# A change to a kernel

A Trainium2 kernel in Tile for eight cores. Each change is traced through the code before it is run; then its result is given, and at the end why.

## The inputs

From the reference program:

~~~python
kernel_name = 'mk_decoder_preln_d1_seqx_r4_e0f460'
~~~

The reference program's inputs, by name, type and shape, before any split over the cores:

~~~text
x: bfloat16 [16, 256, 512]
ctx_2048: bfloat16 [16, 256, 512]
L0_attn_q_w: bfloat16 [512, 512]
L0_attn_q_b: bfloat16 [512]
L0_attn_k_w: bfloat16 [512, 512]
L0_attn_k_b: bfloat16 [512]
L0_attn_v_w: bfloat16 [512, 512]
L0_attn_v_b: bfloat16 [512]
L0_attn_o_w: bfloat16 [512, 512]
L0_attn_o_b: bfloat16 [512]
L0_xattn_ssm_kernel: bfloat16 [32, 512]
L0_xattn_D: bfloat16 [32]
L0_ffn_w_gate_up: bfloat16 [2816, 512]
L0_ffn_w_down: bfloat16 [512, 1408]
~~~

## The kernel

This version passes the check below. Lines that stand in the diff are not repeated here, as marked.

~~~python
import concourse.bass as bass
import concourse.tile as tile
from concourse import mybir
from concourse.masks import make_identity
BF = mybir.dt.bfloat16
F16 = mybir.dt.float16
F32 = mybir.dt.float32
AF = mybir.ActivationFunctionType
OP = mybir.AluOpType
AX = mybir.AxisListType
ALL8 = ("core_a", "core_b", "hbm")
GROUPS = [list(range(8))]
SCALE = 1.0 / 32**0.5
LN_EPS = 1e-5
Q_EPS = 1e-8
QMAX = 127.0
MAGIC32 = 12582912.0
MAGIC16 = 1536.0
KS = 64.0
WS = 64.0
def input_shard_spec():
    return {
        "x": (ALL8, None, None),
        "ctx_2048": (ALL8, None, None),
        "L0_ffn_w_gate_up": (ALL8, None),
        "L0_ffn_w_down": (ALL8, None),
    }
def win(ap, off, dims):
    return bass.AP(ap.tensor, ap.offset + off, [list(ap.ap[0])] + [list(d) for d in dims])
def kernel(tc, ins, outs):
    nc = tc.nc
    V, A, G, T, S = nc.vector, nc.scalar, nc.gpsimd, nc.tensor, nc.sync
    x_d, c_d = ins["x"], ins["ctx_2048"]
    out = outs[0]
    from contextlib import ExitStack
    with ExitStack() as top:
        cp = top.enter_context(tc.sbuf_pool(name="const", bufs=1))
# ... lines 38 to 86 stand in the diff
            r = wk.tile([128, 1], F32, name=name, bufs=4)
            G.tensor_tensor(r[:], ve[:], nhalf[:], OP.pow)
            return r
        def ln_stats(src, nm):
            st = wk.tile([128, 6], F32, name="bst")
            V.bn_stats(st[:], src)
# ... lines 93 to 371 stand in the diff
                for kc in range(4):
                    T.matmul(pg[:], lhsT=xqT[:, kc, :], rhs=W1[:, rr, kc * 352 : kc * 352 + 352], start=(kc == 0), stop=(kc == 3))
# ... lines 374 to 407 stand in the diff
~~~

## The check

Each version is built for the chip and then run in the instruction-level simulator with its race detector on. The run must end, and the outputs must be finite and agree with the reference within bounds. A version can fail by a data race, a semaphore race, a deadlock, NaN or inf, wrong values, a read of memory that it has not written, or a refusal by the build. The simulator fills memory that was never written with NaN and refuses most reads of bytes that still belong to an earlier tile. Tile gives a tile its slot at its first write; tiles of one tag take their slots in the order in which the code first writes them, while other ready work may be reordered; a deadlock over slots is found when the kernel is built. The race detector takes semaphore waits and drains, with what follows from them, as order. Queue order serves between TensorE's matmuls and transposes, except in the row-tile case below; on another engine it does not order a compute instruction's write after an earlier compute instruction's read, whatever the distance. It also counts as data races, when nothing orders them, two engines on one PSUM bank and 32-partition quadrant, reads included; two matmuls from different row tiles of one tiling mode into one bank and quadrant; and two Pool instructions in which different Q7 cores both read or both write the same 16 partitions, the cores being counted from each operand's start partition. A wait on an engine's compute instruction covers its earlier compute instructions. Most reads of SBUF or PSUM bytes last written under another tensor's name are refused, padding included.

## Change 1, to the kernel above

~~~diff
--- before.py
+++ after.py
@@ -38,49 +38,24 @@
         wk = top.enter_context(tc.sbuf_pool(name="work", bufs=2))
         ps = top.enter_context(tc.psum_pool(name="ps", bufs=4))
         dp = top.enter_context(tc.tile_pool(name="dr", bufs=1, space=bass.MemoryType.DRAM))
-        xs = [cp.tile([128, 512], BF, name=f"xs{t}") for t in range(4)]
-        for t in range(4):
-            S.dma_start(out=xs[t][:], in_=x_d[t // 2, (t % 2) * 128 : (t % 2) * 128 + 128, :])
-        kpad = cp.tile([32, 640], F16, name="kpad")
-        kraw = cp.tile([32, 512], BF, name="kraw")
-        dcol = cp.tile([32, 1], F32, name="dcol")
-        A.dma_start(out=kraw[:], in_=ins["L0_xattn_ssm_kernel"][:, :])
-        G.dma_start(out=dcol[:], in_=ins["L0_xattn_D"][:].unsqueeze(1))
-        WT = {n: cp.tile([128, 4, 512], BF, name=f"wt_{n}") for n in "qkvo"}
         W1 = cp.tile([128, 8, 1408], F16, name="W1")
         W2 = cp.tile([128, 8, 704], BF, name="W2")
-        Y8 = cp.tile([128, 2, 2, 64, 64], F16, name="Y8")
+        WTo = cp.tile([128, 4, 512], BF, name="WTo")
         x1 = [cp.tile([128, 512], F32, name=f"x1_{t}") for t in range(4)]
+        mts = [cp.tile([128, 128], BF, name=f"mt{t}") for t in range(4)]
         ident = cp.tile([128, 128], BF, name="ident")
         ident16 = cp.tile([128, 128], F16, name="ident16")
-        make_identity(nc, ident[:])
-        V.tensor_copy(ident16[:], ident[:])
-        mask = cp.tile([128, 128], BF, name="mask")
-        G.memset(mask[:], 0.0)
-        G.affine_select(out=mask[:], in_=mask[:], pattern=[[-1, 128]], compare_op=OP.is_ge,
-                        fill=-1e30, base=0, channel_multiplier=1)
-        maskT = cp.tile([128, 128], BF, name="maskT")
-        G.memset(maskT[:], 0.0)
-        G.affine_select(out=maskT[:], in_=maskT[:], pattern=[[1, 128]], compare_op=OP.is_ge,
-                        fill=-1e30, base=0, channel_multiplier=-1)
-        E0 = cp.tile([128, 128], BF, name="E0")
-        V.memset(E0[:], 0.0)
-        V.memset(E0[0:1, :], 1.0)
+        MB = cp.tile([128, 4, 128], BF, name="MB")
+        MTB = cp.tile([128, 4, 128], BF, name="MTB")
         Egc = cp.tile([128, 4], BF, name="Egc")
         Eg = cp.tile([128, 4, 128], BF, name="Eg")
-        with nc.allow_low_precision("0/1 values"):
-            V.tensor_reduce(out=Egc[:], in_=ident[:].rearrange("p (r g) -> p g r", r=4)[:, 0:4, :],
-                            axis=AX.X, op=OP.add)
-        V.tensor_copy(Eg[:], Egc[:].unsqueeze(2).broadcast_to([128, 4, 128]))
         nhalf = cp.tile([128, 1], F32, name="nhalf")
-        V.memset(nhalf[:], -0.5)
+        m1536 = cp.tile([128, 1], F32, name="m1536")
+        p1536 = cp.tile([128, 1], F32, name="p1536")
         qb = cp.tile([128, 4], BF, name="qb")
         kb = cp.tile([128, 4], BF, name="kb")
-        vbz = cp.tile([128, 4, 128], BF, name="vbz")
-        crow = cp.tile([128, 512], F16, name="crow")
-        obz = cp.tile([128, 512], BF, name="obz")
-        V.memset(vbz[:], 0.0)
-        V.memset(obz[:], 0.0)
+        qbs = cp.tile([128, 4], F32, name="qbs")
+        kbs = cp.tile([128, 4], F32, name="kbs")
         def rstd(mv, name):
             ve = wk.tile([128, 1], F32, name="ve")
             G.tensor_scalar(ve[:], mv[:, 1:2], LN_EPS, None, OP.add)
@@ -93,279 +68,318 @@
             mv = wk.tile([128, 2], F32, name=f"mv{nm}", bufs=4)
             V.bn_aggr(mv[:], st[:])
             return mv, rstd(mv, f"r{nm}")
-        with ExitStack() as att:
-            ap_ = att.enter_context(tc.sbuf_pool(name="att", bufs=1))
-            xT = ap_.tile([128, 4, 512], F16, name="xT")
-            qT = ap_.tile([128, 4, 512], F16, name="qT")
-            kT = ap_.tile([128, 4, 512], F16, name="kT")
-            Vg = ap_.tile([128, 4, 16, 33], F16, name="Vg")
-            kv = [ap_.tile([128, 2, 64, 40], F16, name=f"kv{h}") for h in range(2)]
-            with ExitStack() as early:
-                ep = early.enter_context(tc.sbuf_pool(name="early", bufs=1))
-                wn = {}
-                for n, eng in (("q", S), ("k", A), ("v", S)):
-                    wn[n] = ep.tile([128, 4, 512], BF, name=f"wn_{n}")
-                    eng.dma_start(out=wn[n][:], in_=ins[f"L0_attn_{n}_w"][:, :].rearrange("(m p) d -> p m d", p=128))
-                cx = [ep.tile([128, 512], BF, name=f"cx{t}") for t in range(4)]
-                for t in range(4):
-                    S.dma_start(out=cx[t][:], in_=c_d[t // 2, (t % 2) * 128 : (t % 2) * 128 + 128, :])
-                A.dma_start(out=qb[:], in_=ins["L0_attn_q_b"][:].rearrange("(m p) -> p m", p=128))
-                A.dma_start(out=kb[:], in_=ins["L0_attn_k_b"][:].rearrange("(m p) -> p m", p=128))
-                w1n = [ep.tile([128, 512], BF, name=f"w1n{i}") for i in range(3)]
-                for i, n in enumerate((128, 128, 96)):
-                    S.dma_start(out=w1n[i][0:n, :], in_=ins["L0_ffn_w_gate_up"][i * 128 : i * 128 + n, :])
-                w2n = ep.tile([64, 1408], BF, name="w2n")
-                S.dma_start(out=w2n[:], in_=ins["L0_ffn_w_down"][:, :])
-                wn["o"] = ep.tile([128, 4, 512], BF, name="wn_o")
-                S.dma_start(out=wn["o"][:], in_=ins["L0_attn_o_w"][:, :].rearrange("(m p) d -> p m d", p=128))
-                S.dma_start(out=vbz[:, :, 0:1], in_=ins["L0_attn_v_b"][:].rearrange("(m p) -> p m", p=128).unsqueeze(2))
-                S.dma_start(out=obz[0:1, :], in_=ins["L0_attn_o_b"][:].unsqueeze(0))
-                V.memset(kpad[:, 0:128], 0.0)
-                A.mul(kpad[:, 128:640], kraw[:], 1.0 / KS)
-                V.tensor_tensor(dcol[:], kraw[:, 0:1], dcol[:], OP.add)
-                V.tensor_scalar(kpad[:, 128:129], dcol[:], 1.0 / KS, None, OP.mult)
-                ks = dp.tile([32, 640], F16, name="ks")
-                S.dma_start(out=ks[:, :], in_=kpad[:])
-                def transpose4(src, evac):
-                    p = ps.tile([128, 4, 128], F16, name="m")
-                    for c in range(4):
-                        T.transpose(p[:, c, :], src[:, c * 128 : c * 128 + 128], ident16[:])
-                    evac(p)
-                for t in range(4):
-                    mv, r = ln_stats(xs[t][:], "1")
-                    xn = wk.tile([128, 512], F16, name="xn")
-                    V.tensor_scalar(xn[:], xs[t][:], mv[:, 0:1], r[:], OP.subtract, OP.mult)
-                    transpose4(xn, lambda p: V.tensor_copy(xT[:, :, t * 128 : t * 128 + 128], p[:]))
-                def wtrans(n):
-                    for h in range(2):
-                        p = ps.tile([128, 2, 512], BF, name="m")
-                        for k2 in range(2):
-                            for m in range(4):
-                                kc = h * 2 + k2
-                                T.transpose(p[:, k2, m * 128 : m * 128 + 128], wn[n][:, m, kc * 128 : kc * 128 + 128], ident[:])
-                        (A.copy if h else V.tensor_copy)(WT[n][:, h * 2 : h * 2 + 2, :], p[:])
-                qbs = cp.tile([128, 4], F32, name="qbs")
-                kbs = cp.tile([128, 4], F32, name="kbs")
-                V.tensor_scalar(qbs[:], qb[:], SCALE, None, OP.mult)
-                V.tensor_copy(kbs[:], kb[:])
-                V.memset(Vg[:, :, :, 32:33], 1.0)
-                for n in "qkv":
-                    wtrans(n)
+        def transpose4(src, evac):
+            p = ps.tile([128, 4, 128], F16, name="m")
+            for c in range(4):
+                T.transpose(p[:, c, :], src[:, c * 128 : c * 128 + 128], ident16[:])
+            evac(p)
+        ap_ = top.enter_context(tc.sbuf_pool(name="att", bufs=1))
+        qT = ap_.tile([128, 4, 2, 2, 128], F16, name="qT")
+        kT = ap_.tile([128, 4, 2, 2, 128], F16, name="kT")
+        Vg = ap_.tile([128, 4, 16, 33], F16, name="Vg")
+        kv = [ap_.tile([128, 2, 64, 40], F16, name=f"kv{h}") for h in range(2)]
+        Y8 = [ap_.tile([128, 2, 64, 64], F16, name=f"Y8{h}") for h in range(2)]
+        pp = top.enter_context(tc.sbuf_pool(name="pt", bufs=1))
+        def attention(b, half):
+            t = 2 * b + half
+            mt = mts[t]
+            def masked(sb, M, ng, w):
+                for c in range(4):
+                    for r in range(4):
+                        rs = slice(32 * r, 32 * r + 32)
+                        T.matmul(sb[r][:, :, w - 128 + 32 * c : w - 96 + 32 * c], lhsT=M[rs, c, :],
+                                 rhs=ident[rs, rs].unsqueeze(1).broadcast_to([32, ng, 32]),
+                                 start=(c == 0), stop=False, skip_group_check=True)
+            ng = 2 if half else 4
+            w = 128 * (half + 1)
+            for g0 in range(0, 4, ng):
+                sb = [ps.tile([128, ng, w], F32, name="s") for r in range(4)]
+                masked(sb, MB, ng, w)
+                for gi in range(ng):
+                    for r in range(4):
+                        rs = slice(32 * r, 32 * r + 32)
+                        T.matmul(sb[r][:, gi, :].rearrange("p (a k) -> p a k", k=128), lhsT=qT[rs, g0 + gi, half, b, :],
+                                 rhs=kT[rs, g0 + gi, 0 : half + 1, b, :], start=False, stop=(gi == ng - 1), skip_group_check=True)
+                with nc.allow_low_precision("row max rounded to bf16"):
+                    for r in range(4):
+                        V.tensor_reduce(out=mt[:, 32 * r + g0 : 32 * r + g0 + ng], in_=sb[r][:], axis=AX.X, op=OP.max, negate=True)
+            p = ps.tile([128, 128], BF, name="m")
+            T.transpose(p[:], mt[:], ident[:])
+            mT = pp.tile([128, 128], BF, name="mT", bufs=2)
+            V.tensor_copy(mT[:], p[:])
+            P = []
+            for kt in range(half + 1):
+                sb = [ps.tile([128, 4, 128], F32, name="s") for r in range(4)]
+                if kt == half:
+                    masked(sb, MTB, 4, 128)
+                for g in range(4):
+                    for r in range(4):
+                        rs = slice(32 * r, 32 * r + 32)
+                        T.matmul(sb[r][:, g, :], lhsT=kT[rs, g, kt, b, :], rhs=qT[rs, g, half, b, :],
+                                 start=(g == 0 and kt != half), stop=False, skip_group_check=True)
+                    for r in range(4):
+                        rs = slice(32 * r, 32 * r + 32)
+                        T.matmul(sb[r][:, g, :], lhsT=Eg[rs, g, :], rhs=mT[rs, :], start=False, stop=(g == 3), skip_group_check=True)
+                Pt = pp.tile([128, 16, 128], F16, name="P", bufs=3)
+                for r in range(4):
+                    A.activation(Pt[:].rearrange("p (g r) q -> p r g q", r=4)[:, r], sb[r][:], AF.Exp)
+                P.append(Pt)
+            on = pp.tile([128, 16, 32], F16, name="on", bufs=2)
+            for hh in range(2):
+                p = ps.tile([128, 8, 33], F32, name="m")
+                for h8 in range(8):
+                    h = hh * 8 + h8
+                    for kt in range(half + 1):
+                        T.matmul(p[:, h8, :], lhsT=P[kt][:, h, :], rhs=Vg[:, 2 * b + kt, h, :],
+                                 start=(h8 == 0 and kt == 0), stop=(kt == half), skip_group_check=True)
+                rc = pp.tile([128, 8, 1], F32, name="rc", bufs=2)
+                V.reciprocal(rc[:], p[:, :, 32:33])
+                V.tensor_tensor(on[:, hh * 8 : hh * 8 + 8, :], p[:, :, 0:32], rc[:].broadcast_to([128, 8, 32]), OP.mult)
+            oT = pp.tile([128, 4, 128], F16, name="oT", bufs=2)
+            transpose4(on[:].rearrange("p h d -> p (h d)"), lambda p: A.copy(oT[:], p[:]))
+            p = ps.tile([128, 512], F32, name="m")
+            for kc in range(4):
+                T.matmul(p[:], lhsT=oT[:, kc, :], rhs=WTo[:, kc, :], start=(kc == 0), stop=(kc == 3))
+            V.tensor_tensor(x1[t][:], p[:], x1[t][:], OP.add)
+        with ExitStack() as early:
+            ep = early.enter_context(tc.sbuf_pool(name="early", bufs=1))
+            xs = [ep.tile([128, 512], BF, name=f"xs{t}") for t in range(4)]
+            wn = {}
+            def loadw(n, eng):
+                wn[n] = ep.tile([128, 4, 512], BF, name="wn", bufs=3)
+                eng.dma_start(out=wn[n][:], in_=ins[f"L0_attn_{n}_w"][:, :].rearrange("(m p) d -> p m d", p=128))
+            def loadx(t):
+                S.dma_start(out=xs[t][:], in_=x_d[t // 2, (t % 2) * 128 : (t % 2) * 128 + 128, :])
+            loadx(0)
+            loadw("q", A)
+            loadx(2)
+            loadx(1)
+            loadw("k", S)
+            loadx(3)
+            A.dma_start(out=qb[:], in_=ins["L0_attn_q_b"][:].rearrange("(m p) -> p m", p=128))
+            A.dma_start(out=kb[:], in_=ins["L0_attn_k_b"][:].rearrange("(m p) -> p m", p=128))
+            loadw("v", S)
+            kpad = ep.tile([32, 640], F16, name="kpad")
+            kraw = ep.tile([32, 512], BF, name="kraw")
+            dcol = ep.tile([32, 1], F32, name="dcol")
+            S.dma_start(out=kraw[:], in_=ins["L0_xattn_ssm_kernel"][:, :])
+            G.dma_start(out=dcol[:], in_=ins["L0_xattn_D"][:].unsqueeze(1))
+            cx = [ep.tile([128, 512], BF, name=f"cx{t}") for t in range(4)]
+            for t in (0, 2, 1, 3):
+                S.dma_start(out=cx[t][:], in_=c_d[t // 2, (t % 2) * 128 : (t % 2) * 128 + 128, :])
+            w1n = [ep.tile([128, 512], BF, name=f"w1n{i}") for i in range(3)]
+            for i, n in enumerate((128, 128, 96)):
+                S.dma_start(out=w1n[i][0:n, :], in_=ins["L0_ffn_w_gate_up"][i * 128 : i * 128 + n, :])
+            w2n = ep.tile([64, 1408], BF, name="w2n")
+            S.dma_start(out=w2n[:], in_=ins["L0_ffn_w_down"][:, :])
+            vb = ep.tile([128, 4], BF, name="vb")
+            S.dma_start(out=vb[:], in_=ins["L0_attn_v_b"][:].rearrange("(m p) -> p m", p=128))
+            obB = ep.tile([128, 512], BF, name="obB")
+            S.dma_start(out=obB[:], in_=ins["L0_attn_o_b"][:].unsqueeze(0).broadcast_to([128, 512]))
+            loadw("o", S)
+            V.memset(nhalf[:], -0.5)
+            make_identity(nc, ident[:])
+            V.tensor_copy(ident16[:], ident[:])
+            V.memset(m1536[:], -MAGIC16)
+            V.memset(p1536[:], MAGIC16)
+            V.tensor_scalar(qbs[:], qb[:], SCALE, None, OP.mult)
+            V.tensor_copy(kbs[:], kb[:])
+            V.memset(Vg[:, :, :, 32:33], 1.0)
+            for M, sgn in ((MB, 1), (MTB, -1)):
+                G.memset(M[:], 0.0)
+                for r in range(4):
+                    rs = slice(32 * r, 32 * r + 32)
+                    G.affine_select(out=M[rs], in_=M[rs], pattern=[[-32 * sgn, 4], [sgn, 128]], compare_op=OP.is_ge,
+                                    fill=-1e30, base=0, channel_multiplier=-sgn)
+            with nc.allow_low_precision("0/1 values"):
+                V.tensor_reduce(out=Egc[:], in_=ident[:].rearrange("p (r g) -> p g r", r=4)[:, 0:4, :], axis=AX.X, op=OP.add)
+            V.tensor_copy(Eg[:], Egc[:].unsqueeze(2).broadcast_to([128, 4, 128]))
+            for t in range(4):
+                V.memset(mts[t][:], 0.0)
+            xT = ep.tile([128, 4, 2, 2, 128], F16, name="xT")
+            WT = {n: ep.tile([128, 4, 512], BF, name=f"wt_{n}") for n in "qkv"}
+            WT["o"] = WTo
+            def ln1(t):
+                mv, r = ln_stats(xs[t][:], "1")
+                xn = wk.tile([128, 512], F16, name="xn")
+                V.tensor_scalar(xn[:], xs[t][:], mv[:, 0:1], r[:], OP.subtract, OP.mult)
+                transpose4(xn, lambda p: V.tensor_copy(xT[:, :, t % 2, t // 2, :], p[:]))
+            def wtrans(n):
+                for h in range(2):
+                    p = ps.tile([128, 2, 512], BF, name="m")
+                    for k2 in range(2):
+                        for m in range(4):
+                            kc = h * 2 + k2
+                            T.transpose(p[:, k2, m * 128 : m * 128 + 128], wn[n][:, m, kc * 128 : kc * 128 + 128], ident[:])
+                    (A.copy if h else V.tensor_copy)(WT[n][:, h * 2 : h * 2 + 2, :], p[:])
+            def qk(half):
+                for m in range(4):
+                    p = ps.tile([128, 2, 256], F32, name="m")
+                    for i, n in enumerate("qk"):
+                        for kc in range(4):
+                            T.matmul(p[:, i, :], lhsT=WT[n][:, kc, m * 128 : m * 128 + 128],
+                                     rhs=xT[:, kc, half].rearrange("p b t -> p (b t)"), start=(kc == 0), stop=(kc == 3))
+                    A.activation(qT[:, m, half].rearrange("p b t -> p (b t)"), p[:, 0, :], AF.Identity, bias=qbs[:, m : m + 1], scale=SCALE)
+                    V.tensor_scalar(kT[:, m, half].rearrange("p b t -> p (b t)"), p[:, 1, :], kbs[:, m : m + 1], None, OP.add)
+            def vproj(half):
                 for b in range(2):
-                    sl = slice(b * 256, b * 256 + 256)
-                    for m in range(4):
-                        p = ps.tile([128, 2, 256], F32, name="m")
-                        for i, n in enumerate("qk"):
-                            for kc in range(4):
-                                T.matmul(p[:, i, :], lhsT=WT[n][:, kc, m * 128 : m * 128 + 128], rhs=xT[:, kc, sl],
-                                         start=(kc == 0), stop=(kc == 3))
-                        A.activation(qT[:, m, sl], p[:, 0, :], AF.Identity, bias=qbs[:, m : m + 1], scale=SCALE)
-                        V.tensor_scalar(kT[:, m, sl], p[:, 1, :], kbs[:, m : m + 1], None, OP.add)
-                    for t in (2 * b, 2 * b + 1):
-                        p = ps.tile([128, 512], F32, name="m")
-                        for kc in range(4):
-                            T.matmul(p[:], lhsT=xT[:, kc, t * 128 : t * 128 + 128], rhs=WT["v"][:, kc, :],
-                                     start=(kc == 0), stop=(kc == 3))
-                        A.copy(Vg[:, t, :, 0:32], p[:].rearrange("p (h d) -> p h d", h=16))
-                wtrans("o")
-                p = ps.tile([128, 512], F32, name="m")
-                for kc in range(4):
-                    T.matmul(p[:], lhsT=vbz[:, kc, :], rhs=WT["o"][:, kc, :], start=(kc == 0), stop=(kc == 3))
-                V.tensor_tensor(crow[:], p[:], obz[:], OP.add)
-                w1s = cp.tile([128, 4, 352], F16, name="w1s")
-                w2s = cp.tile([128, 11, 64], BF, name="w2s")
-                def quant_rows(src, n, width, tag, dt, pre):
-                    am = wk.tile([128, 1], F32, name="wam")
-                    V.tensor_reduce(out=am[0:n], in_=src[0:n], axis=AX.X, op=OP.max, apply_absolute_value=True)
-                    sc = wk.tile([128, 1], F32, name="wsc")
-                    V.tensor_scalar(sc[0:n], am[0:n], 1.0 / QMAX, Q_EPS, OP.mult, OP.max)
-                    inv = wk.tile([128, 1], F32, name="winv")
-                    V.reciprocal(inv[0:n], sc[0:n])
-                    f = ep.tile([128, width], F32, name="wf" + tag, bufs=1)
-                    V.tensor_scalar(f[0:n], src[0:n], inv[0:n], QMAX, OP.mult, OP.min)
-                    V.tensor_scalar(f[0:n], f[0:n], -QMAX, MAGIC32, OP.max, OP.add)
-                    q = ep.tile([128, width], dt, name="wq" + tag, bufs=3 if tag == "1" else 1)
-                    if pre != 1.0:
-                        V.tensor_scalar(sc[0:n], sc[0:n], pre, None, OP.mult)
-                    V.tensor_scalar(q[0:n], f[0:n], MAGIC32, sc[0:n], OP.subtract, OP.mult)
-                    return q
-                q1 = [quant_rows(w1n[i], n, 512, "1", F16, WS) for i, n in enumerate((128, 128, 96))]
-                for h in range(2):
-                    p = ps.tile([128, 2, 352], F16, name="m")
-                    for k2 in range(2):
-                        kc = 2 * h + k2
-                        for i, n in enumerate((128, 128, 96)):
-                            T.transpose(p[:, k2, i * 128 : i * 128 + n], q1[i][0:n, kc * 128 : kc * 128 + 128], ident16[0:n, 0:n])
-                    A.copy(w1s[:, 2 * h : 2 * h + 2, :], p[:])
-                q2 = quant_rows(w2n, 64, 1408, "2", BF, 1.0)
-                p = ps.tile([128, 11, 64], BF, name="m")
-                for i in range(11):
-                    T.transpose(p[:, i, :], q2[0:64, i * 128 : i * 128 + 128], ident[0:64, 0:64])
-                A.copy(w2s[:], p[:])
-                with tc.collective(replica_groups=GROUPS, shared_outs=[W1[:], W2[:]], sems=2) as cc:
-                    s1, s2 = cc.sems
-                    n1 = cc.remote_dma_broadcast_einops(W1[:], w1s[:].rearrange("p a b -> p (a b)"), remote_sem=s1, repeat="R p f -> S p R f")
-                    n2 = cc.remote_dma_broadcast_einops(W2[:], w2s[:].rearrange("p a b -> p (a b)"), remote_sem=s2, repeat="R p f -> S p R f")
-                    cc.wait_inc(s1, n1, acquire=[W1[:]])
-                    cc.wait_inc(s2, n2, acquire=[W2[:]])
-                for half in range(2):
-                    for b in range(2):
-                        t = b * 2 + half
-                        KX = ep.tile([128, 64, 12], F16, name="KX", bufs=2)
-                        def evac(p):
-                            v = p[:].rearrange("p c (h i) -> p (c h) i", i=8)
-                            A.copy(KX[:, :, 0:8], v)
-                            V.tensor_copy(KX[:, :, 8:12], v[:, :, 0:4])
-                        cf = ep.tile([128, 4, 128], F16, name="cf", bufs=2)
-                        V.tensor_copy(cf[:], win(cx[t][:], 127, [(128, 4), (-1, 128)]))
-                        transpose4(cf[:].rearrange("p a b -> p (a b)"), evac)
-                        k0 = KX[:]
-                        V.tensor_tensor(
-                            kv[half][:, b].rearrange("p n (d i) -> p n d i", i=8),
-                            win(k0, 0, [(12, 64), (0, 5), (1, 8)]),
-                            win(k0, 0, [(12, 64), (1, 5), (1, 8)]),
-                            OP.mult,
-                        )
-            pp = att.enter_context(tc.sbuf_pool(name="pt", bufs=1, reuse_waits="tile"))
-            for b in range(2):
-                o = b * 256
-                mt = pp.tile([128, 2, 128], BF, name="mt", bufs=2)
-                V.memset(mt[:], 0.0)
-                sets = [(0, 0, 4), (1, 0, 2), (1, 2, 2)]
-                for qt, g0, ng in sets:
-                    w = 128 * (qt + 1)
-                    sb = [ps.tile([128, ng, w], F32, name="s") for r in range(4)]
-                    for r in range(4):
-                        T.matmul(sb[r][:, :, w - 128 : w], lhsT=ident[:], rhs=mask[:].unsqueeze(1).broadcast_to([128, ng, 128]),
-                                 start=True, stop=False, skip_group_check=True)
-                    for gi in range(ng):
-                        for r in range(4):
-                            rs = slice(32 * r, 32 * r + 32)
-                            T.matmul(sb[r][:, gi, :], lhsT=qT[rs, g0 + gi, o + qt * 128 : o + qt * 128 + 128],
-                                     rhs=kT[rs, g0 + gi, o : o + w], start=False, stop=(gi == ng - 1), skip_group_check=True)
-                    with nc.allow_low_precision("row max rounded to bf16"):
-                        for r in range(4):
-                            V.tensor_reduce(out=mt[:, qt, 32 * r + g0 : 32 * r + g0 + ng], in_=sb[r][:], axis=AX.X, op=OP.max, negate=True)
-                mT = pp.tile([128, 2, 128], BF, name="mT", bufs=2)
-                p = ps.tile([128, 2, 128], BF, name="m")
-                for qt in range(2):
-                    T.transpose(p[:, qt, :], mt[:, qt, :], ident[:])
-                V.tensor_copy(mT[:], p[:])
-                mTf = mT[:].rearrange("p a q -> p (a q)")
-                P0 = pp.tile([128, 16, 256], F16, name="P0", bufs=2)
-                P1 = pp.tile([128, 16, 128], F16, name="P1", bufs=2)
-                for kt, g0, ng in [(0, 0, 2), (0, 2, 2), (1, 0, 4)]:
-                    w = 256 - 128 * kt
-                    sb = [ps.tile([128, ng, w], F32, name="s") for r in range(4)]
-                    for r in range(4):
-                        T.matmul(sb[r][:, :, 0:128], lhsT=ident[:], rhs=maskT[:].unsqueeze(1).broadcast_to([128, ng, 128]),
-                                 start=True, stop=False, skip_group_check=True)
-                    for gi in range(ng):
-                        g = g0 + gi
-                        for r in range(4):
-                            rs = slice(32 * r, 32 * r + 32)
-                            T.matmul(sb[r][:, gi, :], lhsT=kT[rs, g, o + kt * 128 : o + kt * 128 + 128],
-                                     rhs=qT[rs, g, o + 256 - w : o + 256], start=False, stop=False, skip_group_check=True)
-                        for r in range(4):
-                            rs = slice(32 * r, 32 * r + 32)
-                            T.matmul(sb[r][:, gi, :], lhsT=Eg[rs, g, :], rhs=mTf[rs, 256 - w : 256],
-                                     start=False, stop=(gi == ng - 1), skip_group_check=True)
-                    Pt = P1 if kt else P0
-                    for r in range(4):
-                        dst = Pt[:].rearrange("p (g r) q -> p g r q", r=4)[:, g0 : g0 + ng, r, :]
-                        A.activation(dst, sb[r][:], AF.Exp)
-                for qt in range(2):
-                    t = 2 * b + qt
-                    on = pp.tile([128, 16, 32], F16, name="on", bufs=2)
-                    for hh in range(2):
-                        p = ps.tile([128, 8, 33], F32, name="m")
-                        for h8 in range(8):
-                            h = hh * 8 + h8
-                            if qt == 0:
-                                T.matmul(p[:, h8, :], lhsT=P0[:, h, 0:128], rhs=Vg[:, 2 * b, h, :], start=(h8 == 0), stop=True, skip_group_check=True)
-                            else:
-                                T.matmul(p[:, h8, :], lhsT=P0[:, h, 128:256], rhs=Vg[:, 2 * b, h, :], start=(h8 == 0), stop=False, skip_group_check=True)
-                                T.matmul(p[:, h8, :], lhsT=P1[:, h, :], rhs=Vg[:, 2 * b + 1, h, :], start=False, stop=True, skip_group_check=True)
-                        rc = pp.tile([128, 8, 1], F32, name="rc", bufs=2)
-                        V.reciprocal(rc[:], p[:, :, 32:33])
-                        V.tensor_tensor(on[:, hh * 8 : hh * 8 + 8, :], p[:, :, 0:32], rc[:].broadcast_to([128, 8, 32]), OP.mult)
-                    oT = pp.tile([128, 4, 128], F16, name="oT", bufs=2)
-                    transpose4(on[:].rearrange("p h d -> p (h d)"), lambda p: A.copy(oT[:], p[:]))
+                    t = 2 * b + half
                     p = ps.tile([128, 512], F32, name="m")
                     for kc in range(4):
-                        T.matmul(p[:], lhsT=oT[:, kc, :], rhs=WT["o"][:, kc, :], start=(kc == 0), stop=False)
-                    T.matmul(p[:], lhsT=E0[:], rhs=crow[:], start=False, stop=True)
-                    V.tensor_tensor(x1[t][:], p[:], xs[t][:], OP.add)
+                        T.matmul(p[:], lhsT=xT[:, kc, half, b, :], rhs=WT["v"][:, kc, :], start=(kc == 0), stop=(kc == 3))
+                    A.copy(Vg[:, t, :, 0:32], p[:].rearrange("p (h d) -> p h d", h=16))
+            ln1(0)
+            ln1(2)
+            wtrans("q")
+            wtrans("k")
+            qk(0)
+            wtrans("v")
+            vproj(0)
+            ln1(1)
+            ln1(3)
+            G.memset(kpad[:, 0:128], 0.0)
+            A.mul(kpad[:, 128:640], kraw[:], 1.0 / KS)
+            V.tensor_tensor(dcol[:], kraw[:, 0:1], dcol[:], OP.add)
+            V.tensor_scalar(kpad[:, 128:129], dcol[:], 1.0 / KS, None, OP.mult)
+            ks = dp.tile([32, 640], F16, name="ks")
+            S.dma_start(out=ks[:, :], in_=kpad[:])
+            wtrans("o")
+            vbB = ep.tile([128, 4, 128], BF, name="vbB")
+            V.tensor_copy(vbB[:], vb[:].unsqueeze(2).broadcast_to([128, 4, 128]))
+            p = ps.tile([128, 512], F32, name="m")
+            for kc in range(4):
+                T.matmul(p[:], lhsT=vbB[:, kc, :], rhs=WTo[:, kc, :], start=(kc == 0), stop=(kc == 3))
+            crow = ep.tile([128, 512], F32, name="crow")
+            V.tensor_tensor(crow[:], p[:], obB[:], OP.add)
+            for t in (0, 2, 1, 3):
+                G.tensor_tensor(x1[t][:], xs[t][:], crow[:], OP.add)
+            attention(0, 0)
+            attention(1, 0)
+            qk(1)
+            vproj(1)
+            def ctx(half):
+                for b in range(2):
+                    t = b * 2 + half
+                    KX = ep.tile([128, 64, 12], F16, name="KX", bufs=2)
+                    def evac(p):
+                        v = p[:].rearrange("p c (h i) -> p (c h) i", i=8)
+                        A.copy(KX[:, :, 0:8], v)
+                        G.tensor_copy(KX[:, :, 8:12], KX[:, :, 0:4])
+                    cf = ep.tile([128, 4, 128], F16, name="cf", bufs=2)
+                    G.tensor_copy(cf[:], win(cx[t][:], 127, [(128, 4), (-1, 128)]))
+                    transpose4(cf[:].rearrange("p a b -> p (a b)"), evac)
+                    k0 = KX[:]
+                    V.tensor_tensor(
+                        kv[half][:, b].rearrange("p n (d i) -> p n d i", i=8),
+                        win(k0, 0, [(12, 64), (0, 5), (1, 8)]),
+                        win(k0, 0, [(12, 64), (1, 5), (1, 8)]),
+                        OP.mult,
+                    )
+            ctx(0)
+            w1s = ep.tile([128, 4, 352], F16, name="w1s")
+            w2s = ep.tile([128, 11, 64], BF, name="w2s")
+            def quant_rows(src, n, width, tag, dt, pre):
+                am = wk.tile([128, 1], F32, name="wam")
+                V.tensor_reduce(out=am[0:n], in_=src[0:n], axis=AX.X, op=OP.max, apply_absolute_value=True)
+                sc = wk.tile([128, 1], F32, name="wsc")
+                V.tensor_scalar(sc[0:n], am[0:n], 1.0 / QMAX, Q_EPS, OP.mult, OP.max)
+                inv = wk.tile([128, 1], F32, name="winv")
+                V.reciprocal(inv[0:n], sc[0:n])
+                f = ep.tile([128, width], F32, name="wf" + tag, bufs=1)
+                G.tensor_scalar(f[0:n], src[0:n], inv[0:n], QMAX, OP.mult, OP.min)
+                G.tensor_scalar(f[0:n], f[0:n], -QMAX, MAGIC32, OP.max, OP.add)
+                q = ep.tile([128, width], dt, name="wq" + tag, bufs=3 if tag == "1" else 1)
+                if pre != 1.0:
+                    V.tensor_scalar(sc[0:n], sc[0:n], pre, None, OP.mult)
+                G.tensor_scalar(q[0:n], f[0:n], MAGIC32, sc[0:n], OP.subtract, OP.mult)
+                return q
+            q1 = [quant_rows(w1n[i], n, 512, "1", F16, WS) for i, n in enumerate((128, 128, 96))]
+            for h in range(2):
+                p = ps.tile([128, 2, 352], F16, name="m")
+                for k2 in range(2):
+                    kc = 2 * h + k2
+                    for i, n in enumerate((128, 128, 96)):
+                        T.transpose(p[:, k2, i * 128 : i * 128 + n], q1[i][0:n, kc * 128 : kc * 128 + 128], ident16[0:n, 0:n])
+                A.copy(w1s[:, 2 * h : 2 * h + 2, :], p[:])
+            q2 = quant_rows(w2n, 64, 1408, "2", BF, 1.0)
+            p = ps.tile([128, 11, 64], BF, name="m")
+            for i in range(11):
+                T.transpose(p[:, i, :], q2[0:64, i * 128 : i * 128 + 128], ident[0:64, 0:64])
+            A.copy(w2s[:], p[:])
+            with tc.collective(replica_groups=GROUPS, shared_outs=[W1[:], W2[:]], sems=2) as cc:
+                s1, s2 = cc.sems
+                n1 = cc.remote_dma_broadcast_einops(W1[:], w1s[:].rearrange("p a b -> p (a b)"), remote_sem=s1, repeat="R p f -> S p R f")
+                n2 = cc.remote_dma_broadcast_einops(W2[:], w2s[:].rearrange("p a b -> p (a b)"), remote_sem=s2, repeat="R p f -> S p R f")
+                cc.wait_inc(s1, n1, acquire=[W1[:]])
+                cc.wait_inc(s2, n2, acquire=[W2[:]])
+            ctx(1)
+        xp = top.enter_context(tc.sbuf_pool(name="xat", bufs=2, reuse_waits="tile"))
+        fp = top.enter_context(tc.sbuf_pool(name="ffn", bufs=2, reuse_waits="tile"))
+        def conv(half):
             for c in range(4):
-                half = c // 2
-                Tt = ap_.tile([128, 8, 512], F16, name="Tt", bufs=2)
+                Tt = xp.tile([128, 4, 512], F16, name="Tt", bufs=2)
                 k0 = ks[:, :]
-                S.dma_start(out=Tt[:], in_=bass.AP(k0.tensor, k0.offset + c * 8 * 640 + 1, [[1, 128], [640, 8], [1, 512]]))
-                for hh in range(8):
-                    h16 = (c % 2) * 8 + hh
+                S.dma_start(out=Tt[:], in_=bass.AP(k0.tensor, k0.offset + (half * 16 + c * 4) * 640 + 1, [[1, 128], [640, 4], [1, 512]]))
+                for hh in range(4):
+                    h16 = c * 4 + hh
                     p = ps.tile([128, 4, 2, 40], F32, name="m")
                     for d in range(4):
                         T.matmul(p[:, d:4, :, :], lhsT=Tt[:, hh, d * 128 : d * 128 + 128],
                                  rhs=kv[half][:].rearrange("p b (c h) e -> p h c b e", c=4)[:, h16, 0 : 4 - d],
                                  start=(d == 0), stop=(d == 3))
-                    A.copy(Y8[:, :, half].rearrange("p b (c h) e -> p h c b e", c=4)[:, h16, :, :, 0:40], p[:])
-                if c % 2:
-                    for b in range(2):
-                        y = Y8[:, b, half]
-                        for d in (1, 2, 3):
-                            ro, ri = (8 - d) * 8, d * 8
-                            G.tensor_copy(y[:, :, ro + d : ro + 8], y[:, :, ri : ri + 8 - d])
-                            G.tensor_copy(y[:, :, ro : ro + d], y[:, :, ri + 8 - d : ri + 8])
-        xp = top.enter_context(tc.sbuf_pool(name="xat", bufs=2, reuse_waits="tile"))
-        for t in range(4):
+                    A.copy(Y8[half][:].rearrange("p b (c h) e -> p h c b e", c=4)[:, h16, :, :, 0:40], p[:])
+            for b in range(2):
+                y = Y8[half][:, b]
+                for d in (1, 2, 3):
+                    ro, ri = (8 - d) * 8, d * 8
+                    G.tensor_copy(y[:, :, ro + d : ro + 8], y[:, :, ri : ri + 8 - d])
+                    G.tensor_copy(y[:, :, ro : ro + d], y[:, :, ri + 8 - d : ri + 8])
+        def xattn(t):
             b, half = t // 2, t % 2
             mv, r = ln_stats(x1[t][:], "2")
             xn = wk.tile([128, 512], F16, name="xn")
             V.tensor_scalar(xn[:], x1[t][:], mv[:, 0:1], r[:], OP.subtract, OP.mult)
-            p = ps.tile([128, 4, 128], F16, name="m")
-            for c in range(4):
-                T.transpose(p[:, c, :], xn[:, c * 128 : c * 128 + 128], ident16[:])
             QX = xp.tile([128, 64, 16], F16, name="QX")
-            v = p[:].rearrange("p c (h i) -> p (c h) i", i=8)
-            A.copy(QX[:, :, 0:8], v)
-            V.tensor_copy(QX[:, :, 8:15], v[:, :, 0:7])
+            def evac(p):
+                v = p[:].rearrange("p c (h i) -> p (c h) i", i=8)
+                A.copy(QX[:, :, 0:8], v)
+                V.tensor_copy(QX[:, :, 8:15], v[:, :, 0:7])
+            transpose4(xn, evac)
             P8 = xp.tile([128, 64, 8, 8], F16, name="P8")
-            V.tensor_tensor(P8[:], Y8[:, b, half].rearrange("p n (d j) -> p n d j", j=8),
+            V.tensor_tensor(P8[:], Y8[half][:, b].rearrange("p n (d j) -> p n d j", j=8),
                             win(QX[:], 0, [(16, 64), (1, 8), (1, 8)]), OP.mult)
-            P4 = xp.tile([128, 64, 4, 8], F16, name="P4")
-            V.tensor_tensor(P4[:], P8[:, :, 0:4, :], P8[:, :, 4:8, :], OP.add)
+            V.tensor_tensor(P8[:, :, 0:4, :], P8[:, :, 0:4, :], P8[:, :, 4:8, :], OP.add)
             P2 = xp.tile([128, 2, 64, 8], F16, name="P2")
-            V.tensor_tensor(P2[:].rearrange("p d n j -> p n d j"), P4[:, :, 0:2, :], P4[:, :, 2:4, :], OP.add)
+            V.tensor_tensor(P2[:].rearrange("p d n j -> p n d j"), P8[:, :, 0:2, :], P8[:, :, 2:4, :], OP.add)
+            P2f = P2[:].rearrange("p d n j -> p d (n j)")
             p = ps.tile([128, 512], F32, name="m")
-            P2f = P2[:].rearrange("p d n j -> p d (n j)")
             for lc in range(4):
                 for d in range(2):
                     T.matmul(p[:, lc * 128 : lc * 128 + 128], lhsT=P2f[:, d, lc * 128 : lc * 128 + 128], rhs=ident16[:],
                              start=(lc == 0 and d == 0), stop=(d == 1), skip_group_check=True)
             V.scalar_tensor_tensor(x1[t][:], p[:], KS, x1[t][:], OP.mult, OP.add)
-        fp = top.enter_context(tc.sbuf_pool(name="ffn", bufs=2, reuse_waits="tile"))
-        every = fp.tile([128, 4, 8, 512], BF, name="every", bufs=1)
-        for t in range(4):
+        def ffn(t):
             b, half = t // 2, t % 2
             mv, r = ln_stats(x1[t][:], "3")
             xf = fp.tile([128, 512], F32, name="xf")
-            V.tensor_scalar(xf[:], x1[t][:], mv[:, 0:1], r[:], OP.subtract, OP.mult)
+            V.tensor_scalar(xf[:], x1[t][:], mv[:, 0:1], None, OP.subtract)
             am = fp.tile([128, 1], F32, name="am")
             V.tensor_reduce(out=am[:], in_=xf[:], axis=AX.X, op=OP.max, apply_absolute_value=True)
+            V.tensor_tensor(am[:], am[:], r[:], OP.mult)
             sx = fp.tile([128, 1], F32, name="sx")
             V.tensor_scalar(sx[:], am[:], 1.0 / QMAX, Q_EPS, OP.mult, OP.max)
             inv = fp.tile([128, 1], F32, name="inv")
             V.reciprocal(inv[:], sx[:])
-            V.tensor_scalar(sx[:], sx[:], 1.0 / WS, None, OP.mult)
-            V.tensor_scalar(xf[:], xf[:], inv[:], QMAX, OP.mult, OP.min)
+            V.tensor_tensor(inv[:], inv[:], r[:], OP.mult)
+            sw = fp.tile([128, 1], F32, name="sw")
+            V.tensor_scalar(sw[:], sx[:], 1.0 / WS, None, OP.mult)
             xq = fp.tile([128, 512], F16, name="xq")
-            V.tensor_scalar(xq[:], xf[:], -QMAX, MAGIC16, OP.max, OP.add)
-            p = ps.tile([128, 4, 128], F16, name="m")
-            for c in range(4):
-                T.transpose(p[:, c, :], xq[:, c * 128 : c * 128 + 128], ident16[:])
-            xqT = fp.tile([128, 4, 128], BF, name="xqT")
-            V.tensor_scalar(xqT[:], p[:], -MAGIC16, None, OP.add)
+            V.tensor_scalar(xq[:], xf[:], inv[:], MAGIC16, OP.mult, OP.add)
+            V.tensor_scalar(xq[:], xq[:], MAGIC16 + QMAX, MAGIC16 - QMAX, OP.min, OP.max)
+            xqT = fp.tile([128, 4, 128], F16, name="xqT")
+            transpose4(xq, lambda p: A.activation(xqT[:], p[:], AF.Identity, bias=m1536[:]))
             h = fp.tile([128, 4, 352], F32, name="h")
+            hm4 = fp.tile([128, 4], F32, name="hm4")
             for rr in range(4):
                 pg = ps.tile([128, 352], F32, name="s")
                 pu = ps.tile([128, 352], F32, name="s")
@@ -374,34 +388,50 @@
                 for kc in range(4):
                     T.matmul(pu[:], lhsT=xqT[:, kc, :], rhs=W1[:, rr + 4, kc * 352 : kc * 352 + 352], start=(kc == 0), stop=(kc == 3))
                 sg = fp.tile([128, 352], F32, name="sg", bufs=2)
-                A.activation(sg[:], pg[:], AF.Silu, scale=sx[:])
+                A.activation(sg[:], pg[:], AF.Silu, scale=sw[:])
                 V.tensor_tensor(h[:, rr, :], pu[:], sg[:], OP.mult)
+                V.tensor_reduce(out=hm4[:, rr : rr + 1], in_=h[:, rr, :], axis=AX.X, op=OP.max, apply_absolute_value=True)
             hf = h[:].rearrange("p r n -> p (r n)")
             hm = fp.tile([128, 1], F32, name="hm")
-            V.tensor_reduce(out=hm[:], in_=hf, axis=AX.X, op=OP.max, apply_absolute_value=True)
+            V.tensor_reduce(out=hm[:], in_=hm4[:], axis=AX.X, op=OP.max)
             sh = fp.tile([128, 1], F32, name="sh")
-            V.tensor_scalar(sh[:], hm[:], sx[:], 1.0 / QMAX, OP.mult, OP.mult)
+            V.tensor_scalar(sh[:], hm[:], sw[:], 1.0 / QMAX, OP.mult, OP.mult)
             V.tensor_scalar(sh[:], sh[:], Q_EPS, None, OP.max)
             ih = fp.tile([128, 1], F32, name="ih")
             V.reciprocal(ih[:], sh[:])
-            V.tensor_tensor(ih[:], ih[:], sx[:], OP.mult)
-            V.tensor_scalar(hf, hf, ih[:], QMAX, OP.mult, OP.min)
+            V.tensor_tensor(ih[:], ih[:], sw[:], OP.mult)
             hq = fp.tile([128, 1408], F16, name="hq")
-            V.tensor_scalar(hq[:], hf, -QMAX, MAGIC16, OP.max, OP.add)
+            A.activation(hq[:], hf, AF.Identity, bias=p1536[:], scale=ih[:])
+            V.tensor_scalar(hq[:], hq[:], MAGIC16 + QMAX, MAGIC16 - QMAX, OP.min, OP.max)
             hT = fp.tile([128, 11, 128], BF, name="hT")
             for i0, ni in ((0, 6), (6, 5)):
                 p = ps.tile([128, ni, 128], F16, name="m")
                 for i in range(ni):
                     T.transpose(p[:, i, :], hq[:, (i0 + i) * 128 : (i0 + i) * 128 + 128], ident16[:])
-                V.tensor_scalar(hT[:, i0 : i0 + ni, :], p[:], -MAGIC16, None, OP.add)
+                if i0:
+                    V.tensor_scalar(hT[:, i0 : i0 + ni, :], p[:], -MAGIC16, None, OP.add)
+                else:
+                    A.activation(hT[:, i0 : i0 + ni, :], p[:], AF.Identity, bias=m1536[:])
             p = ps.tile([128, 512], F32, name="m")
             for i in range(11):
                 T.matmul(p[:].rearrange("p (r c) -> p r c", r=8), lhsT=hT[:, i, :], rhs=W2[:, :, i * 64 : i * 64 + 64], start=(i == 0), stop=(i == 10))
             fin = fp.tile([128, 512], BF, name="fin", bufs=2)
             V.scalar_tensor_tensor(fin[:], p[:], sh[:], x1[t][:], OP.mult, OP.add)
-            ev = every[:, t]
-            with tc.collective(replica_groups=GROUPS, shared_outs=[ev], sems=1) as cc:
+            every = dp.tile([128, 8, 512], BF, name=f"every{t}")
+            with tc.collective(replica_groups=GROUPS, shared_outs=[every[:, :, :]], sems=1) as cc:
                 (rv,) = cc.sems
-                n = cc.remote_dma_broadcast_einops(ev, fin[:], remote_sem=rv, repeat="R p f -> S p R f")
-                cc.wait_inc(rv, n, acquire=[ev])
-            S.dma_start(out=out[:, :, :].rearrange("(r b) (h p) d -> b h p r d", b=2, p=128)[b, half], in_=ev)
+                n = cc.remote_dma_broadcast_einops(every[:, :, :], fin[:], remote_sem=rv, repeat="R p f -> S p R f")
+                cc.wait_inc(rv, n, acquire=[every[:, :, :]])
+            S.dma_start(out=out[:, :, :].rearrange("(r b) (h p) d -> b h p r d", b=2, p=128)[b, half], in_=every[:, :, :])
+        conv(0)
+        attention(0, 1)
+        attention(1, 1)
+        xattn(0)
+        xattn(2)
+        conv(1)
+        ffn(0)
+        xattn(1)
+        ffn(2)
+        xattn(3)
+        ffn(1)
+        ffn(3)
~~~

### Trace

1. Hunks, in order.
- Hunk 1 (constants): drops `mask`, `maskT`, `E0`, `vbz`, `obz`. Adds `MB`, `MTB`, `mts`, `WTo`, `m1536`, `p1536`. `Y8` moves to the `att` pool as two tiles.
- Hunk 2 (body):
  - `qT`/`kT` become [128,4,2,2,128].
  - `attention(b, half)` builds its mask with 32-row matmuls.
  - `early` holds the loads. `wn` is one tag with 3 slots for four weights.
  - `MB`/`MTB` are filled by Pool on partition slices.
  - `crow` is folded into `x1` on Pool, and quantisation moves to Pool.
  - `Tt` is halved and `P4` goes.
  - FFN scaling is rewritten and `xqT` is F16.
- Hunk 3: per-`rr` maxima, activation rounding, `every` in DRAM, and a new stage order.

2. SBUF space, in bytes per partition, with small tiles at 32.
- const: 22528+11264+4096+8192+1024+512+2048+32+1024+96+128 = 50944.
- work: about 3136.
- att: 4096+4096+4224+20480+32768 = 65664.
- pt: 512+12288+2048+64+2048 = 16960.
- early: 4096+12288+1280+1024+32+4096+3072+2816+32+1024+4096+12288+1024+2048+3072+2048+2816+1408+2048+3072+5632+2816 = 72128.
- Total 208832, against about 212992 (208 KiB). It fits by about 4 KiB. After `early` closes, `xat` (32768) and `ffn` (about 36000) take less than `early` left.

3. Does the `wn` tag with `bufs=3` deadlock? First writes run q, k, v, o. The o load on S waits until the q transposes have read slot 0. Those need q's load on A and `ident` from Pool/Vector, none of which sits behind the o load. The later S item `ks` waits on `kpad`, which does not feed q. No cycle.

4. Mask values. `masked` computes, at column 32c+j, M[32r+j, c, q]. For `MB`, sgn=1, the select tests -32c+q-k >= 0, so key 32c+k is kept when it is at most the query. For `MTB` the sign flips, the output partition is the key and the column is the query, and it keeps query >= key. At c=0, `start` clears the bank's bits. c=1..3 then overwrite clear columns, and the QK matmuls add. For half=1, w=256 and columns 0..127 have clear bits, so QK overwrites there. Values agree.

5. Do two row tiles share a PSUM bank? Row tile r takes `M[rs]` and `qT[rs]` and writes only `sb[r]`. [128,4,128] and [128,2,256] F32 are each exactly 2048 bytes, one bank. Four `s` and four `m` slots make eight banks. The bank rule is met by the one-tile-per-r list.

6. Maxima: `mts` columns 32r+g, g<4, are written and the rest zeroed. `Egc[p,g]` is 1 where p%32==g, so row 32r+g of `mT` is picked. The `P` tag has 3 slots and at most two live per call. Fine.

7. Bias row: `vbB` repeats v's bias over 128 columns, so every row of `p` is vb·Wo. `obB` is a broadcast load. `x1 = xs + crow` is written on Pool from SBUF operands before `attention` adds to it. The PSUM read of `p` is Vector's, so Pool touches no PSUM. `G.tensor_copy(KX[:, :, 8:12], KX[:, :, 0:4])` likewise reads SBUF.

8. FFN: 1536±127 lies in [1024,2048), where fp16 has step 1, so both fp16 writes round to integers. The clamp to 1409..1663 equals ±127. `am` times `r` equals the former maximum of the scaled row. `m1536` and `p1536` are memset before use. `W1` and `xqT` are both F16.

9. Now the Pool fill:
`G.memset(M[:], 0.0)`
`G.affine_select(out=M[rs], in_=M[rs], ...)`, rs = 32r..32r+31.
The replaced selects covered all 128 partitions from 0, so core k always served 16k..16k+15. Under the check, cores are counted from the operand's start partition.
- r=0: cores 0, 1 on 0..31, as in the memset.
- r=1: cores 0, 1 on 32..63. The memset used cores 2, 3 there.
- r=2: cores 0, 1 on 64..95, against 4, 5.
- r=3: cores 0, 1 on 96..127, against 6, 7.

10. Is memset to select on the same tile ordered? It is a read after write on the same bytes, so Tile records a dependency. The Trainium skill's GPSIMD page states that consecutive Pool instructions are no barrier between Q7 cores and that a semaphore wait is required. If Tile emits that wait, this pair closes. The printed lines do not show it.

11. Among the selects of one tile: r=1 writes 32..63 and r=2 writes 64..95, disjoint partitions. No conflict.

12. Across tiles: the last select of `MB` (r=3) reads and writes 96..127 with cores 0, 1. The next Pool instruction in code order is `G.memset(MTB[:], 0.0)`, which writes 96..111 with core 6 and 112..127 with core 7. Two Pool instructions thus write the same 16 partitions from different cores. The check's clause counts reads against reads as well, so it is not limited to shared bytes. `MB` and `MTB` are separate tiles, so there is no data dependency between the two. Pool queue order does not hold one core behind another.

13. Does reordering rescue it? If `memset(MTB)` goes before the `MB` selects, the select r=1 of `MB` needs only `memset(MB)` for its data, and the `MTB` memset on cores 2, 3 faces it with no data dependency. Data dependencies alone need not order the pair.

14. After the loop the same question returns. The `MTB` select r=3 is followed later by `G.tensor_tensor(x1[t][:], ...)` over all 128 partitions. That waits on `crow`, which descends from `ident`, `vbB` and `WTo`, none of which waits for the `MTB` selects. `kpad`'s memset covers only 0..31 from start 0, so cores match there.

15. Remaining places. Quantisation on Pool starts at partition 0 for n=128, 96, 64, so cores match. `conv` copies cover full partitions. `P8` added in place uses identical output and input patterns. `every` in DRAM is broadcast, acquired, then stored. How the collective treats a DRAM target is not shown in these lines.

16. Weighing. Arithmetic, space, slots and banks hold. The weak place is the partition-sliced `affine_select` on Pool, whose cores no longer match those of its full-width Pool neighbours, with no data dependency between the `MB` selects and the `MTB` memset. That would be reported early, before any value is compared. The doubt is whether the detector applies the clause to different tiles, or whether Tile inserts a wait by itself. The forecast is a data race on Pool.

Verdict before the run: it fails with a data race (chance of passing: 37 in 100).

### Result

The version passed the check.

## Why change 1 passed

A near version was refused by the build:

~~~text
AssertionError: matmul: the stationary operand (lhsT) lowers to [[4096, 128], [64, 16], [1, 8]], which must be a [K, M] pattern with exactly one free dimension (got 3 dims including the partition dim); slice or rearrange lhsT so its free dims merge (the compiler back end: "RHS AP can only have one free dimension")
~~~

From that version to this one:

~~~diff
--- before.py
+++ after.py
@@ -350,9 +350,11 @@
                             win(QX[:], 0, [(16, 64), (1, 8), (1, 8)]), OP.mult)
             V.tensor_tensor(P8[:, :, 0:4, :], P8[:, :, 0:4, :], P8[:, :, 4:8, :], OP.add)
-            V.tensor_tensor(P8[:, :, 0:2, :], P8[:, :, 0:2, :], P8[:, :, 2:4, :], OP.add)
+            P2 = xp.tile([128, 2, 64, 8], F16, name="P2")
+            V.tensor_tensor(P2[:].rearrange("p d n j -> p n d j"), P8[:, :, 0:2, :], P8[:, :, 2:4, :], OP.add)
+            P2f = P2[:].rearrange("p d n j -> p d (n j)")
             p = ps.tile([128, 512], F32, name="m")
             for lc in range(4):
                 for d in range(2):
-                    T.matmul(p[:, lc * 128 : lc * 128 + 128], lhsT=P8[:, lc * 16 : lc * 16 + 16, d, :], rhs=ident16[:],
+                    T.matmul(p[:, lc * 128 : lc * 128 + 128], lhsT=P2f[:, d, lc * 128 : lc * 128 + 128], rhs=ident16[:],
                              start=(lc == 0 and d == 0), stop=(d == 1), skip_group_check=True)
             V.scalar_tensor_tensor(x1[t][:], p[:], KS, x1[t][:], OP.mult, OP.add)
~~~

The change adds the halves of `P8` in place and still needs the last sum as a stationary operand. `P2 = xp.tile([128, 2, 64, 8], F16, name="P2")` keeps it legal: in `P2f[:, d, lc * 128 : lc * 128 + 128]` the steps 8 and 1 merge into one run of 128 elements, so K=128, M=128 and one free dimension. The near version passed `P8[:, lc * 16 : lc * 16 + 16, d, :]`. There the step from n to n is 64 elements for a run of only 8, which cannot merge; the message prints exactly `[[4096, 128], [64, 16], [1, 8]]`. The rule comes from the message.

The other exposed place is the Pool mask fill. For r=1 to 3, `G.memset(M[:], 0.0)` and `affine_select` on `M[rs]` put different cores on the same bytes, but each select reads and writes what the memset wrote, and Tile makes semaphores for such dependencies. The four selects of one tile touch disjoint partitions. `MB` and `MTB` share no bytes. Whether a wait separates the last `MB` select from the `MTB` memset is not printed. The check's clause names 16 partitions and not shared bytes, so the pass alone does not show whether a wait orders the pair or the detector leaves it out.

On a chip. No chip run of this version is shown, and a pass in the simulator leaves that open.

The trace in hindsight. Steps 12 to 14 led to a false forecast: no race was reported. Their core counts stand. Step 12 did not establish that no wait separates the pair, or that the detector applies the clause across two tiles; step 16 named both doubts, and the pass does not decide between them. Step 14 overlooks `rstd`: in code order `ln1` runs its Pool instructions after the selects, `V.tensor_scalar(xn[:], ...)` waits for their result, and a wait on Vector's later write of `crow` covers that instruction, so in that order the `x1` additions do follow the `MTB` selects. Step 13 is also incomplete: with `memset(MTB)` issued before `memset(MB)`, a wait on the latter covers the former. Step 10 left open a wait that Tile's own dependency tracking supplies.

No step tested the operand of `lhsT=P2f[:, d, lc * 128 : lc * 128 + 128]`. In `xattn`, step 15 looked only at the `P8` addition in place. The printed shape of `P2` shows the merge. The byte totals in step 2 recount correctly: 208832, leaving about 4,000.

To carry over. When a temporary is folded into a strided view, check that each matmul's `lhsT` still merges to one free dimension. Before calling two Pool instructions on different cores a race, check whether a wait already orders them, directly or through another engine.
